# A change to a kernel

A Trainium2 kernel in raw Bass. Each change is traced through the code before it is run; then its result is given, and at the end why.

## The inputs

From the reference program:

~~~python
kernel_name = 'mk_perceiver_d1_seqx_r4_973fd2'
~~~

The reference program's inputs, by name, type and shape:

~~~text
x: float32 [16, 64, 512]
ctx_1024: float32 [16, 1601, 256]
L0_xattn_Wq: float32 [512, 512]
L0_xattn_bq: float32 [512]
L0_xattn_Wk: float32 [256, 512]
L0_xattn_bk: float32 [512]
L0_xattn_Wv: float32 [256, 512]
L0_xattn_bv: float32 [512]
L0_xattn_Wkv_dca: float32 [256, 1024]
L0_xattn_bkv_dca: float32 [1024]
L0_xattn_qn_w: float32 [32]
L0_xattn_qn_b: float32 [32]
L0_xattn_kn_w: float32 [32]
L0_xattn_kn_b: float32 [32]
L0_xattn_kn_dca_w: float32 [32]
L0_xattn_kn_dca_b: float32 [32]
L0_xattn_Wo: float32 [512, 512]
L0_xattn_bo: float32 [512]
L0_attn_Wq: float32 [512, 512]
L0_attn_Wk: float32 [512, 128]
L0_attn_Wv: float32 [512, 128]
L0_attn_Wo: float32 [512, 512]
L0_ffn_w_gate_router: float32 [8, 512]
L0_ffn_w_gate_proj: float32 [8, 192, 512]
L0_ffn_w_up_proj: float32 [8, 192, 512]
L0_ffn_w_down_proj: float32 [8, 512, 192]
~~~

## The kernel

This version passes the check below. Parts that the changes do not touch are left out, as marked.

~~~python
from contextlib import ExitStack
import concourse.bass as bass
from concourse import mybir
ALU = mybir.AluOpType
ACT = mybir.ActivationFunctionType
AX_X = mybir.AxisListType.X
F32 = mybir.dt.float32
F32R = mybir.dt.float32r
U32 = mybir.dt.uint32
I32 = mybir.dt.int32
P = 128
B, SQ, D = 16, 64, 512
SK, DC, DCA = 1601, 256, 16
H, HD = 16, 32
T = B * SQ
NT = T // P
KD = D // P
KC = DC // P
SM = SK - DCA
CH = -(-SM // P)
LAST = CH - 1
LM = SM - LAST * P
DCA_ROW = 64
PAIRS = H // 2
GROUPS = H // 4
VW1 = HD + 1
VBUFS = 6
TAIL_ROWS, DCA_ROWS = (0, 64), (DCA_ROW, 0)
TAIL, PROJ, UNITS = LAST, 2 * CH - 1, 2 * CH
GROUP = [[u + CH * half for u in ((2 * n, 2 * n + 1) if n < 5 else (10, 11, 12))] for half in range(2) for n in range(6)]
GR = len(GROUP)
KV = 4
E_, F = 8, 192
GATE_UP = KD * 2 * F
WHALF = GATE_UP + D
WBLOCK = 2 * WHALF
REGION = T
TILES = 2 * T // P + E_ - 1
SLOT_ROWS = (E_ + 1) * REGION
TOK, TOK_S, GAIN, WEIGHT, FIRST, HIGH, RSTD, SHIFT, ROW = range(D, D + 9)
PICK = 2
CONSTS = P + 2 * NT + 2 * E_ + 2 * TILES + 1
SPARE = 3 * T
SCALE = HD ** -0.5
# ... lines 45 to 51 stand in the diff
def spread(ap, n):
    return ap.unsqueeze(2).to_broadcast([ap.shape[0], ap.shape[1], n])
class Sems:
    def __init__(self, nc, ctx, phase):
        self.nc, self.ctx, self.phase, self.made = nc, ctx, phase, {}
    def __getitem__(self, name):
        if name not in self.made:
            self.made[name] = self.ctx.enter_context(self.nc.semaphore(f"{self.phase}_{name}"))
        return self.made[name]
def transposes(pe, bank, src, ident, n=KD):
    for k in range(n):
        last = pe.transpose(bank[:, k * P:(k + 1) * P], src[:, k * P:(k + 1) * P], ident)
    return last
def product(pe, bank, lhs, rhs):
    n = rhs.shape[1]
    for k in range(n):
        last = pe.matmul(bank, lhs[:, k, :], rhs[:, k, :], start=(k == 0), stop=(k == n - 1))
    return last
def split_product(pe, bank, terms, exact=()):
    todo = list(exact)
    for lhi, llo, rhi, rlo in terms:
        todo += [(lhi, rhi), (lhi, rlo), (llo, rhi)]
    for n, (lhs, rhs) in enumerate(todo):
        last = pe.matmul(bank, lhs, rhs, start=(n == 0), stop=(n == len(todo) - 1))
    return last
def rsqrt_seed(nc, act, seed, log, v, eps, done, count):
    nc.scalar.activation(log, v, ACT.Ln, bias=eps).then_inc(done, 1)
    act.wait_ge(done, count)
    return nc.scalar.activation(seed, log, ACT.Exp, scale=-0.5)
def rsqrt_refine(nc, dve, out, tmp, v, eps, seed, first, second, count):
    nc.vector.scalar_tensor_tensor(out=tmp, in0=v, scalar=eps, in1=seed, op0=ALU.add, op1=ALU.mult).then_inc(first, 1)
    dve.wait_ge(first, count)
    nc.vector.scalar_tensor_tensor(out=tmp, in0=tmp, scalar=-0.5, in1=seed, op0=ALU.mult, op1=ALU.mult).then_inc(second, 1)
    dve.wait_ge(second, count)
    return nc.vector.scalar_tensor_tensor(out=out, in0=tmp, scalar=1.5, in1=seed, op0=ALU.add, op1=ALU.mult)
EARLY = 2
def early_buffer(c):
    return c % 2
LANDING = ((0, 4), (4, 8), (8, LAST))
def load_context(sp, io, g, b, free=None):
    for n, (lo, hi) in enumerate(LANDING):
        if free:
            free(hi - 1)
        sp.dma_start(g.y[:, :, lo * P:hi * P], io["y"][b].rearrange("(k p) t -> p k t", p=P)[:, :, lo * P:hi * P])\
            .then_inc(g.landed[n], 16)
def load_tails(sp, io, g, i):
    sp.dma_start(g.y_tail[:], io["y_tail"][i].rearrange("(k p) t -> p k t", p=P)).then_inc(g.landed[-1], 16)
def prepare(nc, io, g, psum):
    with ExitStack() as ctx:
        def sb(name, shape, dt=F32):
            return ctx.enter_context(nc.sbuf_tensor(name, shape, dt))
        s = Sems(nc, ctx, "prep")
        wk = sb("wk_raw", [P, KC, D])
        wv = sb("wv_raw", [P, KC, D])
        wkd = sb("wkd", [P, KC, D])
        wvd = sb("wvd", [P, KC, D])
        wq = sb("wq", [P, KD, D])
        yd = sb("yd", [P, KC, B * DCA])
        bq = g.o_sb[:].rearrange("p a q n -> p (a q n)")[:, 0:D]
        bkd = g.kc[:, 2]
        bvs = sb("bvs", [P, 2 * KD])
        bvt = sb("bvt", [P, KD])
        bvb = sb("bvb", [P, KD, P])
        msum = sb("msum", [P, KD, H])
        st = sb("st", [P, NT, 6])
        mv = sb("mv", [P, NT, 2])
        rs = sb("rs", [P, NT])
        rlog = sb("rlog", [P, NT])
        rseed = sb("rseed", [P, NT])
        rtmp = sb("rtmp", [P, NT])
        qlog = sb("qlog", [P, 2, H])
        qseed = sb("qseed", [P, 2, H])
        qtmp = sb("qtmp", [P, 2, H])
        xn = sb("xn", [P, 2, D])
        xT = sb("xT", [P, 2, KD, P])
        qc = sb("qc", [P, 2, D])
        sq = g.kc[:, 0:2]
        ss = sb("ss", [P, 2, H])
        qr = sb("qr", [P, 2, H])
        qn = sb("qn", [P, 2, D])
# ... lines 132 to 145 left out
        with nc.Block() as block:
# ... lines 147 to 171 left out
            def _(act):
# ... lines 173 to 189 left out
                def evac_heads(i, u, dst, w, b):
                    act.wait_ge(s["trq"], done(i, u))
                    nc.scalar.activation(dst, psum[:, 4 + u, :].rearrange("p (k t) -> p k t", k=GROUPS),
# ... lines 193 to 269 left out
            def _(dve):
# ... lines 271 to 295 left out
                def center(w):
                    rows, n = w.shape[0], w.shape[1] // HD
                    sums = msum[:].rearrange("p k h -> p (k h)")[0:rows, 0:n]
# ... lines 299 to 304 left out
                def score_range():
# ... lines 306 to 317 left out
                    link(nc.vector.tensor_scalar(power[:, 0, 0:1], power[:, 0, 0:1], SAFE_SCORE ** 2 / (SCALE ** 2 * HD * 15),
# ... lines 319 to 393 left out
            def _(pe):
# ... lines 395 to 413 left out
                def steps(i, heads, more):
                    for u in range(2):
                        project(i, u, not heads and u == 0)
                        if heads:
# ... lines 418 to 449 left out
def score_maxima(nc, io, g, psum):
    K_BANK, TR_BANK, S_BANK, M_BANK = 0, 1, 2, 4
    with ExitStack() as ctx:
# ... lines 453 to 464 left out
        kT = sb("max_kT", [P, GROUPS, P])
# ... lines 466 to 468 left out
        queries = sb("max_q", [P, GROUPS, 4 * SQ])
# ... lines 470 to 482 left out
        with nc.Block() as block:
# ... lines 484 to 499 left out
            def _(pe):
                def chunk(b, c, w):
# ... lines 502 to 511 left out
                    scores(w, kT[:, :, 0:w])
# ... lines 513 to 529 left out
            def _(act):
                def chunk(b, c, w):
# ... lines 532 to 535 left out
                    nc.scalar.activation(kT[:, :, 0:w], psum[:, TR_BANK, :].rearrange("p (g t) -> p g t", g=GROUPS)[:, :, 0:w],
# ... lines 537 to 545 left out
            def _(dve):
                links = s["link"]
                def start(b):
                    nc.vector.memset(queries[:], 0.0).then_inc(s["clear"], 1)
                    dve.wait_ge(s["clear"], b + 1)
                    for i in range(4):
                        rows, at = slice(i * HD, (i + 1) * HD), slice(i * SQ, (i + 1) * SQ)
                        nc.vector.tensor_copy(queries[rows, :, at], g.q[rows, :, bass.ds(b * SQ, SQ)]).then_inc(s["q"], 1)
# ... lines 554 to 588 left out
def cross_attention(nc, io, g, psum):
    K_BANK, V_BANK, TR_BANK, S_BANK, O_BANK = 0, 1, 2, 3, 7
    S_PLACES = (S_BANK, S_BANK + 2, V_BANK)
    with ExitStack() as ctx:
# ... lines 593 to 650 left out
        blocks = [(slice(i * HD, (i + 1) * HD), slice(i % 2 * SQ, (i % 2 + 1) * SQ)) for i in range(4)]
# ... lines 652 to 669 left out
            engine.tensor_tensor(g.ctx[:], g.ctx[:], od[:], ALU.add).then_inc(s["on"], 1)
        with nc.Block() as block:
            @block.sync
            def _(sp):
                def second_values(i, half):
                    rows = slice(DCA_ROWS[half], DCA_ROWS[half] + DCA)
                    sp.wait_ge(s["pv"], unit(i, same_tail((TAIL, UNITS - 1)[half])))
                    sp.dma_start(g.v_last[rows, half, 1, :, 0:HD],
                                 io["vd"][bass.ds(i * (2 * DCA) + half * DCA, DCA), :].rearrange("t (h n) -> t h n", h=H))\
                        .then_inc(s[f"vd{half}"], 16)
# ... lines 680 to 685 left out
                def context(i, half):
                    def free(c):
                        sp.wait_ge(s["yhi"], projected(i, c + CH * (1 - half)))
                        sp.wait_ge(s["ylo"], projected(i, c + CH * (1 - half)))
                    load_context(sp, io, g, i * 2 + (2 - half), free)
# ... lines 691 to 695 left out
                for dst, src in ((g.sa_wq, io["sa_wq"]), (g.sa_wk, io["sa_wk"]), (g.sa_wv, io["sa_wv"]), (g.sa_wo, io["sa_wo"])):
# ... lines 697 to 728 left out
            def _(act):
# ... lines 730 to 746 left out
                def k_evac(i, n):
                    i, n = at(i, n, PROJ)
                    act.wait_ge(s["tr"], projected(i, n))
                    bank = psum[:, TR_BANK, :].rearrange("p (g t) -> p g t", g=GROUPS)
                    if tail(n):
                        for half, first in enumerate(TAIL_ROWS):
                            act.wait_ge(s["sc"], unit(i, same_tail((TAIL, UNITS - 1)[half])))
                            last = nc.scalar.activation(k32[:, 2 + half, :, first:first + LM], bank[:, :, first:first + LM],
# ... lines 755 to 759 left out
                def v_evac(i, n):
# ... lines 761 to 763 left out
                    if tail(n):
                        for half in range(2):
                            rows = slice(half * 64, half * 64 + 64)
                            act.wait_ge(s["pv"], unit(i, same_tail((TAIL, UNITS - 1)[half])))
                            last = nc.scalar.copy(g.v_last[rows, half, 0, :, 0:HD], bank[rows])
# ... lines 769 to 842 left out
                pool.sem_inc(s["on"], 1)
# ... lines 844 to 885 left out
            def _(dve):
# ... lines 887 to 908 left out
                def queries(b, i, u, guarded):
                    dve.wait_ge(s["sc"], unit(i, u))
                    for rows, cols in blocks:
                        nc.vector.tensor_copy(g.qbd[rows, :, cols], g.q[rows, :, bass.ds(b * SQ, SQ)]).then_inc(s["qb"], 1)
# ... lines 913 to 915 left out
                def second_keys(i, half):
                    first = DCA_ROWS[half]
                    dve.wait_ge(s["sc"], unit(i, same_tail((TAIL, UNITS - 1)[half])))
                    nc.vector.tensor_copy(k32[:, 2 + half, :, first:first + DCA],
                                          g.kd[:, :, bass.ds(i * (2 * DCA) + half * DCA, DCA)]).then_inc(s["kd"], 1)
# ... lines 921 to 970 left out
            def _(pe):
# ... lines 972 to 992 left out
                def scores(i, u, j, guarded, values_done=None, turned_done=None):
# ... lines 994 to 1008 left out
                    out = [[psum[:, bank + a, n * P:(n + 1) * P] for a in range(2)] for n in range(GROUPS)]
                    if guarded:
                        for n in range(GROUPS):
# ... lines 1012 to 1015 left out
                    for n in range(GROUPS):
                        for a in range(2):
                            rows = slice(a * 2 * HD, (a + 1) * 2 * HD)
                            last = pe.matmul(out[n][a], k32[rows, k_buf(u), n, :], g.qbd[rows, n, :],
                                             start=not guarded, stop=True, skip_group_check=True)
                    last.then_inc(s["sc"], 1)
                def weighted(i, u, latest):
                    half = u // CH
                    pe.wait_ge(s["ex"], unit(i, u))
                    pe.wait_ge(s["ve"], projected(i, latest if tail(u) else u))
                    if column(u) == 0:
                        pe.wait_ge(s["oe"], i * 2 + (half + 1))
                    if tail(u):
                        pe.wait_ge(s[f"vd{half}"], i * 16 + 16)
                    for n in range(2 if tail(u) else 1):
                        for p in range(PAIRS):
                            for j in range(2):
                                h = 2 * p + j
                                v = g.v_last[:, half, n, h, :] if tail(u) else g.v[:, (u - half) % VBUFS, h, :]
# ... lines 1035 to 1109 left out
        c, at = self.consts, P
        self.before = c[:, 0:P]
# ... lines 1112 to 1119 left out
        self.sums = sb("sums", [P, E_])
# ... lines 1121 to 1132 left out
        self.both = sb("both", [P, R, 2, E_])
# ... lines 1134 to 1158 left out
        last = pe.matmul(psum[:, ROUTE, LOGITS:LOGITS + E_], r.ones[:], r.wr[:, k, :], start=(k == 0), stop=(k == KD - 1))
# ... lines 1160 to 1177 left out
    bank = psum[:, ROUTE, RANKS:RANKS + 3 * E_]
# ... lines 1179 to 1213 left out
        last = nc.vector.bn_aggr(r.mv[:, i, u, :], r.st[:, i, u, :])
# ... lines 1215 to 1225 left out
    nc.vector.tensor_scalar(r.sums[:], psum[:, ROUTE, LOGITS:LOGITS + E_], -1.0, None, ALU.mult).then_inc(r.s["sums"], 1)
# ... lines 1227 to 1233 left out
        last = nc.vector.scalar_tensor_tensor(out=r.logits[:, i, u], in0=r.sums[:], scalar=r.mv[:, i, u, 0:1],
                                              in1=psum[:, ROUTE, LOGITS + u * E_:LOGITS + (u + 1) * E_],
                                              op0=ALU.mult, op1=ALU.add)
# ... lines 1237 to 1241 left out
        last = nc.vector.max(out=r.top[:, i, u, :], in_=r.logits[:, i, u, :])
    r.link(dve, last)
    for u in range(2):
        last = nc.vector.max_index(out=r.idx[:, i, u, :], in_max=r.top[:, i, u, :], in_values=r.logits[:, i, u, :])
# ... lines 1246 to 1249 left out
        last = nc.vector.tensor_tensor(r.pick[:, i, n], r.ids.unsqueeze(1).to_broadcast([P, 2, E_]),
                                       spread(r.chosen[:, i, :, n], E_), ALU.is_equal)
    r.link(dve, last)
    nc.vector.tensor_tensor(r.both[:, i], r.pick[:, i, 0], r.pick[:, i, 1], ALU.add).then_inc(r.s["both"], 1)
# ... lines 1254 to 1266 left out
    bank = psum[:, ROUTE, RANKS:RANKS + 3 * E_]
# ... lines 1268 to 1271 left out
        last = nc.vector.tensor_tensor(r.found[:, n], r.pick[:, i, n], r.rank[:, i], ALU.mult)
# ... lines 1273 to 1296 left out
def self_attention(nc, io, g, psum):
    VW = HD + 1
    OP, TR, QB, KB, SB, PB = 0, 1, 2, 3, 4, 6
    r, R = g.route, ROUNDS
    with ExitStack() as ctx:
# ... lines 1302 to 1304 left out
        wo, wq, wk, wv, wo2, mask = g.wo, g.sa_wq, g.sa_wk, g.sa_wv, g.sa_wo, g.mask
# ... lines 1306 to 1309 left out
        qT = sb("sa_qT", [P, 2, GROUPS, P])
        kT = sb("sa_kT", [P, 2, 2, KV, SQ])
        vv = sb("sa_v", [P, 2, 2, KV, 2, VW])
# ... lines 1313 to 1328 left out
        with nc.Block() as block:
# ... lines 1330 to 1338 left out
            def _(pool):
                nc.gpsimd.memset(vv[:], 0.0).then_inc(s["zero"], 1)
                nc.gpsimd.memset(kT[:], 0.0).then_inc(s["set"], 1)
                pool.wait_ge(s["zero"], 1)
                for b in range(2):
                    pool.wait_ge(s["set"], b + 1)
                    nc.gpsimd.memset(vv[b * SQ:(b + 1) * SQ, :, :, :, b, HD].rearrange("p u j v -> p (u j) v"), 1.0).then_inc(s["set"], 1)
# ... lines 1346 to 1350 left out
            def _(act):
# ... lines 1352 to 1365 left out
                def qv_evac(i, u):
                    act.wait_ge(s["qp"], done(i, u))
                    act.wait_ge(s["sp"], before(i, u))
                    nc.scalar.copy(qT[:, u], psum[:, QB, :].rearrange("p (g t) -> p g t", g=GROUPS)).then_inc(s["qe"], 1)
                    act.wait_ge(s["vp"], done(i, u))
                    act.wait_ge(s["pv"], before(i, u))
                    bank = psum[:, OP, 0:P].rearrange("p (v d) -> p v d", v=KV)
                    for b in range(2):
                        rows = slice(b * SQ, (b + 1) * SQ)
                        for j in range(2):
                            last = nc.scalar.copy(vv[rows, u, j, :, b, 0:HD], bank[j * SQ:(j + 1) * SQ])
# ... lines 1377 to 1420 left out
            def _(dve):
# ... lines 1422 to 1455 left out
                def keys(i, u):
# ... lines 1457 to 1459 left out
                    for n in range(KV):
                        rows = slice(n * HD, (n + 1) * HD)
                        last = nc.vector.tensor_copy(kT[rows, u, :, n, :], bank[rows])
                    last.then_inc(s["ke"], 1)
                def softmax(i, u):
                    dve.wait_ge(s["sp"], done(i, u))
                    dve.wait_ge(s["ex"], before(i, u))
                    nc.vector.scalar_tensor_tensor(
                        out=sm[:, u], in0=psum[:, SB:SB + 2, :].rearrange("p a (h t) -> p (a h) t", t=SQ), scalar=SCALE,
# ... lines 1469 to 1507 left out
                        keys(i, u)
                    softmax(i, 0)
                    if i:
                        route_logits(nc, g, dve, psum, i - 1)
                    softmax(i, 1)
                    if i:
                        route_top(nc, g, dve, i - 1)
                    if more:
                        residual(i + 1, 0)
                    normalise(i, 0)
                    if more:
                        stats(i + 1, 0)
                        norm(i + 1, 0)
                    normalise(i, 1)
                    if more:
                        first_half(i + 1, 1)
                    if i:
                        route_rows(nc, g, dve, i - 1)
                        route_place(nc, g, dve, psum, i - 1)
                    else:
                        route_sums(nc, g, dve, psum)
                    residual2(i, 0)
                    if more:
                        residual2(i, 1)
                        stats2(i, 0)
                        stats2(i, 1)
                    else:
                        stats2(i, 0)
                        residual2(i, 1)
                rounds(dve, steps)
            @block.tensor
            def _(pe):
                for stage in ("trx", "qp", "kp", "vp", "sp", "pt0", "pt1", "pv", "trc", "op2"):
                    pe.sem_inc(s[stage], 2)
                pe.sem_inc(s["op"], 4)
                def out_product(i, u, half):
                    if half == 0:
                        if u:
                            pe.wait_ge(s["tp"], done(i, 0))
                        else:
                            pe.wait_ge(s["ve"], last_one(i, 0))
                    for k in (2 * half, 2 * half + 1):
                        t = i * 2 + u
                        last = pe.matmul(psum[:, OP, :], g.ctxT[:, k // 2, k % 2, t * P + SQ:(t + 1) * P + SQ], wo[:, k, :],
                                         start=(k == 0), stop=(k == KD - 1))
                    if half:
                        last.then_inc(s["op"], 1)
                def turn_x(i, u):
                    pe.wait_ge(s["xn"], done(i, u))
                    if u:
                        pe.wait_ge(s["xe"], last_one(i, u))
                    else:
                        pe.wait_ge(s["cte"], last_one(i, u))
                    transposes(pe, psum[:, TR, :], xn[:, u, :], g.ident[:]).then_inc(s["trx"], 1)
                def qkv(i, u):
                    pe.wait_ge(s["xe"], done(i, u))
                    if u:
                        pe.wait_ge(s["qe"], last_one(i, u))
                    else:
                        pe.wait_ge(s["pe0"], last_one(i, u))
                    for n in range(GROUPS):
                        for k in range(KD):
                            last = pe.matmul(psum[:, QB, n * P:(n + 1) * P], wq[:, k, n * P:(n + 1) * P], xT[:, u, k, 0:P],
                                             start=(k == 0), stop=(k == KD - 1))
                    last.then_inc(s["qp"], 1)
                    if u:
                        pe.wait_ge(s["ke"], last_one(i, u))
                    else:
                        pe.wait_ge(s["pe1"], last_one(i, u))
                    product(pe, psum[:, KB, 0:P], wk, xT[:, u, :, 0:P]).then_inc(s["kp"], 1)
                    if u:
                        pe.wait_ge(s["ve"], last_one(i, u))
                    else:
                        pe.wait_ge(s["tp"], done(i, 1))
                        pe.wait_ge(s["x2"], last_one(i - 1, 1))
                    product(pe, psum[:, OP, 0:P], xT[:, u], wv[:]).then_inc(s["vp"], 1)
                def scores(i, u):
                    pe.wait_ge(s["qe"], done(i, u))
                    pe.wait_ge(s["ke"], done(i, u))
                    pe.wait_ge(s["sm"], last_one(i, u))
                    for n in range(GROUPS):
# ... lines 1589 to 1595 stand in the diff
                    for n in range(2):
                        if u:
                            pe.wait_ge(s[f"pe{n}"], last_one(i, u))
                        elif n == 0:
                            pe.wait_ge(s["qe"], done(i, 1))
                        else:
                            pe.wait_ge(s["ke"], done(i, 1))
                        transposes(pe, psum[:, (QB, KB)[n], :],
                                   pr[:, u, 8 * n:8 * n + 8, :].rearrange("p h t -> p (h t)"), g.ident[:]).then_inc(s[f"pt{n}"], 1)
                def weighted(i, u):
                    pe.wait_ge(s["ve"], done(i, u))
                    pe.wait_ge(s["co"], last_one(i, u))
                    if i == 0 and u == 0:
                        pe.wait_ge(s["last_ce"], 1)
                    if u == 0:
                        pe.wait_ge(s["x2"], last_one(i, u))
                    for p in range(PAIRS):
                        if p % 4 == 0:
                            pe.wait_ge(s[f"pe{p // 4}"], done(i, u))
                        for j in range(2):
                            rows = slice(j * SQ, (j + 1) * SQ)
                            last = pe.matmul(psum[rows, PB + p // 4, (p % 4) * 2 * VW:(p % 4 + 1) * 2 * VW], pT[:, u, p, rows],
                                             vv[:, u, j, p % 4].rearrange("p b n -> p (b n)"), start=True, stop=True)
                    last.then_inc(s["pv"], 1)
                def turn_out(i, u):
                    pe.wait_ge(s["co"], done(i, u))
                    if u:
                        pe.wait_ge(s["cte"], last_one(i, u))
                    elif i:
                        pe.wait_ge(r.s["xe"], i * 2)
                    else:
                        pe.wait_ge(s["xe"], done(i, 1))
                    transposes(pe, psum[:, TR, :], co[:, u, :], g.ident[:]).then_inc(s["trc"], 1)
                def out_product2(i, u, more):
                    pe.wait_ge(s["cte"], done(i, u))
                    if u:
                        pe.wait_ge(s["co"], done(i, 1))
                    elif more:
                        pe.wait_ge(s["tp"], done(i + 1, 1))
                    else:
                        pe.wait_ge(s["tp"], done(i, 1))
                    product(pe, psum[:, (OP, PB)[u], :], cT[:, u], wo2[:]).then_inc(s["op2"], 1)
                turn_x(0, 0)
                pe.wait_ge(s["last_on"], 1)
                transposes(pe, psum[:, PB, :], g.ctx[:].rearrange("p q d -> p (q d)"), g.ident[:], 2).then_inc(s["last_ct"], 1)
                turn_x(0, 1)
                def steps(i, more):
                    qkv(i, 0)
                    if i:
                        pe.wait_ge(s["x2"], done(i - 1, 1))
                        pe.wait_ge(s["xe"], done(i, 1))
                        route_turn(g, pe, i - 1, 0, psum[:, TR, :])
                    qkv(i, 1)
                    if i:
                        pe.wait_ge(r.s["xe"], i * 2 - 1)
                        route_turn(g, pe, i - 1, 1, psum[:, TR, :])
                    scores(i, 0)
                    if i:
                        route_product(g, pe, psum, i - 1, 0)
                        route_product(g, pe, psum, i - 1, 1)
                    if more:
                        out_product(i + 1, 0, 0)
                    scores(i, 1)
                    if more:
                        out_product(i + 1, 0, 1)
                    turn_probs(i, 0)
                    if i:
                        pe.wait_ge(r.s["logits"], i)
                    weighted(i, 0)
                    turn_probs(i, 1)
                    if more:
                        out_product(i + 1, 1, 0)
                    weighted(i, 1)
                    turn_out(i, 0)
                    if more:
                        out_product(i + 1, 1, 1)
                    turn_out(i, 1)
                    if i:
                        route_ranks(g, pe, psum, i - 1)
                    else:
                        route_columns(g, pe, psum)
                    out_product2(i, 0, more)
                    if more:
                        turn_x(i + 1, 0)
                    out_product2(i, 1, more)
                    if more:
                        turn_x(i + 1, 1)
                rounds(pe, steps)
def experts(nc, io, g, psum):
    TR, GU, HT, DN = 0, 2, 4, 6
    XB = 5
    with ExitStack() as ctx:
        def sb(name, shape, dt=F32):
            return ctx.enter_context(nc.sbuf_tensor(name, shape, dt))
        s = Sems(nc, ctx, "moe")
        w = ctx.enter_context(nc.sbuf_tensor("experts", [P, E_ * WBLOCK], F32R, side="right"))
        rest = ctx.enter_context(nc.sbuf_tensor("experts_rest", [P, 2, E_ // 2, D], F32R, side="right"))
        r, raws = g.route, [g.raw[:, n, :] for n in range(2)]
        rows = g.flat[:, 0:XB * ROW].rearrange("p (n d) -> p n d", n=XB)
        xn = g.flat[:, XB * ROW:XB * ROW + 2 * D].rearrange("p (n d) -> p n d", n=2)
        x_hi = sb("moe_xhi", [P, 2, KD, P], F32R)
        x_lo = sb("moe_xlo", [P, 2, KD, P], F32R)
        y = r.y
        total_1 = sb("moe_total", [P, D])
        total = [g.flat[:, XB * ROW + 2 * D:XB * ROW + 3 * D], total_1[:]]
        gate = sb("moe_g", [P, 2, F])
# ... lines 1702 to 1716 left out
        last = ROUNDS - 1
# ... lines 1718 to 1721 left out
        with nc.Block() as blk:
            @blk.sync
            def _(sp):
# ... lines 1725 to 1730 left out
                def rows_in(j):
# ... lines 1732 to 1734 left out
                    sp.dma_start(rows[:, j % XB, :], io["slots"][bass.ds(first, P), :]).then_inc(s[f"rows{j % XB}"], 16)
# ... lines 1736 to 1751 left out
            def _(pool):
                route_scatter(nc, io, g, pool, last)
                for j in range(TILES):
# ... lines 1755 to 1763 left out
                    nc.gpsimd.tensor_tensor(total[n], y[:, n, :], rows[:, j % XB, 0:D], ALU.add).then_inc(s["total"], 1)
# ... lines 1765 to 1769 left out
            def _(act):
# ... lines 1771 to 1774 left out
                def x_norm(j):
                    act.wait_ge(s[f"rows{j % XB}"], 16 * (j // XB + 1))
                    if j >= 2:
                        act.wait_ge(s["tr"], j - 1)
                    row = rows[:, j % XB, :]
# ... lines 1780 to 1831 left out
            def _(dve):
# ... lines 1833 to 1838 left out
                def weights(j):
                    dve.wait_ge(s[f"rows{j % XB}"], 16 * (j // XB + 1))
                    row = rows[:, j % XB, :]
# ... lines 1842 to 1952 left out
def build(nc, io):
    with ExitStack() as ctx:
        psum = ctx.enter_context(nc.psum_tensor("psum", [P, 8, 512], F32))
# ... lines 1956 to 1966 left out
        with ExitStack() as out_ctx:
            g.bo = sb(out_ctx, "bo_sb", [P, D])
            g.ctxT = sb(out_ctx, "ctxT", [P, 2, 2, T + SQ])
            g.wo = sb(out_ctx, "xa_wo", [P, KD, D])
            g.sa_wq = sb(out_ctx, "sa_wq", [P, KD, D])
            g.sa_wk = sb(out_ctx, "sa_wk", [P, KD, P])
            g.sa_wv = sb(out_ctx, "sa_wv", [P, KD, P])
            g.mask = sb(out_ctx, "mask", [P, SQ])
            g.sa_wo = sb(out_ctx, "sa_wo", [P, KD, D])
            g.kc = sb(out_ctx, "kc", [P, 3, D])
            g.o_sb = sb(out_ctx, "o_sb", [P, 2, PAIRS, VW1])
            g.rinv = sb(out_ctx, "rinv", [P, 2, PAIRS])
            g.od = sb(out_ctx, "od", [P, PAIRS, HD])
            g.ctx = sb(out_ctx, "ctx_sb", [P, PAIRS, HD])
            g.ln = {name: sb(out_ctx, f"sa_{name}", [P, 2, n]) for name, n in (("st", 6), ("mv", 2), ("rs", 1), ("rlog", 1), ("rseed", 1), ("rtmp", 1))}
            g.landed = [out_ctx.enter_context(nc.semaphore(f"context_{n}")) for n in range(len(LANDING) + 1)]
            with ExitStack() as xa:
                g.guard = sb(xa, "guard", [1, 1], I32)
                g.bk = sb(xa, "bk_sb", [P, D])
                g.wk_hi = sb(xa, "wk_hi", [P, KC, D], F32R)
                g.wk_lo = sb(xa, "wk_lo", [P, KC, D], F32R)
                g.wv_hi = sb(xa, "wv_hi", [P, KC, D], F32R)
                g.wv_lo = sb(xa, "wv_lo", [P, KC, D], F32R)
                g.q = sb(xa, "q_sb", [P, GROUPS, T])
                g.kd = sb(xa, "kd_sb", [P, GROUPS, B * DCA])
                g.y = sb(xa, "y_sb", [P, KC, LAST * P])
                g.y_tail = sb(xa, "y_tail", [P, KC, P])
                g.qbd = sb(xa, "qbd", [P, GROUPS, 2 * SQ])
                g.y_hi = sb(xa, "y_hi", [P, 3, KC, P], F32R)
                g.y_lo = sb(xa, "y_lo", [P, 3, KC, P], F32R)
                g.k32 = sb(xa, "k32", [P, 4, GROUPS, P])
                g.v = sb(xa, "v_sb", [P, VBUFS, H, VW1])
                g.v_last = sb(xa, "v_last", [P, 2, 2, H, VW1])
                prepare(nc, io, g, psum)
                score_maxima(nc, io, g, psum)
                cross_attention(nc, io, g, psum)
            g.route = Route(nc, moe)
            g.raw = moe.enter_context(nc.sbuf_tensor("expert_raw", [P, 2, WHALF], F32, side="right"))
            self_attention(nc, io, g, psum)
        experts(nc, io, g, psum)
def kernel(**inputs):
    import numpy as np
    import concourse.bacc as bacc
    from concourse.bass_utils import run_bass_kernel_spmd
    a = {k: np.asarray(v) for k, v in inputs.items()}
    f32 = np.float32
    G2 = PAIRS // 4
    kv_w = np.concatenate([a["L0_xattn_Wk"], a["L0_xattn_Wv"]], 1).reshape(DC, H, 2, HD)
    kv_b = np.concatenate([a["L0_xattn_bk"], a["L0_xattn_bv"]]).reshape(H, 2, HD)
    dca_w = a["L0_xattn_Wkv_dca"].reshape(DC, 2, D)
    dca_b = a["L0_xattn_bkv_dca"].reshape(2, D)
    def by_pair(v):
        return v.reshape((G2, 4, 2, HD) + v.shape[1:]).swapaxes(1, 2).reshape((KD, P) + v.shape[1:])
    rows = np.arange(P)
    tail_rows = [((rows >= first) & (rows < first + LM)).astype(f32) for first in TAIL_ROWS]
    dca_rows = [((rows >= first) & (rows < first + DCA)).astype(f32) for first in DCA_ROWS]
    cols = np.stack([np.tile(a[f"L0_xattn_{n}"], 4) for n in ("qn_w", "qn_b", "kn_w", "kn_b", "kn_dca_w", "kn_dca_b")]
                    + [tail_rows[0], dca_rows[0], np.full(P, HD * HEAD_EPS, f32), np.full(P, LN_EPS, f32),
                       tail_rows[1], dca_rows[1]], 1)
    context = a["ctx_1024"]
    tails = np.zeros((B // 2, DC, P), f32)
    for half, first in enumerate(TAIL_ROWS):
        tails[:, :, first:first + LM] = context[half::2, LAST * P:SM].transpose(0, 2, 1)
    wd = a["L0_ffn_w_down_proj"].transpose(0, 2, 1)
    gate_up = np.concatenate([a["L0_ffn_w_gate_proj"], a["L0_ffn_w_up_proj"]], 1).transpose(0, 2, 1)
    gate_up = gate_up.reshape(E_, KD, P, 2 * F).swapaxes(1, 2).reshape(E_, P, GATE_UP)
    tokens = np.arange(NT)[None] * P + rows[:, None]
    arrays = {
        "x": a["x"].reshape(T, D),
        "y": context[:, :SM].transpose(0, 2, 1),
        "y_tail": tails,
        "yd": context[:, SM:].transpose(2, 0, 1).reshape(DC, B * DCA),
        "wq": a["L0_xattn_Wq"], "bq": a["L0_xattn_bq"],
        "wk": kv_w[:, :, 0].reshape(DC, D), "wv": kv_w[:, :, 1].reshape(DC, D), "bk": kv_b[:, 0].reshape(D),
        "wkd": dca_w[:, 0], "wvd": dca_w[:, 1], "bkd": dca_b[0],
        "bv": np.concatenate([by_pair(kv_b[:, 1].reshape(D)), by_pair(dca_b[1])], 0).T,
        "wo": by_pair(a["L0_xattn_Wo"]), "bo": a["L0_xattn_bo"],
        "cols": cols,
        "norms": np.concatenate([a[f"L0_xattn_{n}"] for n in ("qn_w", "qn_b", "kn_w", "kn_b", "kn_dca_w", "kn_dca_b")])[None],
        "select": np.stack([np.ones(P), np.zeros(P), tail_rows[0], dca_rows[0], tail_rows[1], dca_rows[1]]).reshape(3, 2, P)
                    .swapaxes(0, 1).reshape(2, 3 * P).astype(f32),
        "ident": np.eye(P, dtype=f32),
        "mask": np.where(np.arange(SQ)[None] <= rows[:, None] % SQ, 0.0, MASKED).astype(f32),
        "sa_wq": a["L0_attn_Wq"].reshape(D, KV, 4, HD).swapaxes(1, 2).reshape(D, D),
        "sa_wk": a["L0_attn_Wk"], "sa_wv": a["L0_attn_Wv"],
        "sa_wo": a["L0_attn_Wo"].reshape(KV, 2, 2, HD, D).transpose(1, 0, 2, 3, 4).reshape(D, D),
        "wr": a["L0_ffn_w_gate_router"].T,
        "experts": np.concatenate([gate_up, wd[:, 0:P]], 2),
        "wd_rest": np.concatenate([wd[:E_ // 2, P:F], wd[E_ // 2:, P:F]], 1).swapaxes(0, 1),
        "blank": np.stack([np.concatenate([np.zeros((P, D), f32)] + [np.broadcast_to(v, P)[:, None].astype(f32) for v in
                                           (SPARE + rows, SPARE + (n + 1) * P + rows, 0, 0, -1, -1, 0, 0)], 1)
                           for e in range(E_ + 1) for n in (e % 2 * 2, e % 2 * 2 + 1)]).reshape(E_ + 1, 2 * P, ROW),
        "route": np.concatenate([(rows[:, None] < rows[None]).astype(f32)]
                                + [np.broadcast_to(v, (P, v.shape[-1])).astype(f32) for v in
                                   (np.stack([tokens, tokens + 2 * T], 2).reshape(P, 2 * NT), np.arange(E_), np.arange(E_) * REGION,
                                    np.arange(TILES), np.arange(TILES) * P, np.full(1, T))], 1),
    }
    arrays = {f"in_{k}": np.ascontiguousarray(v) for k, v in arrays.items()}
    nc = bacc.Bacc("TRN2", target_bir_lowering=False, num_devices=1)
    io = {k[3:]: nc.dram_tensor(k, v.shape, F32, kind="ExternalInput").ap() for k, v in arrays.items()}
    io["out"] = nc.dram_tensor("out_dram", (SPARE + 5 * P, D), F32, kind="ExternalOutput").ap()
    io["slots"] = nc.dram_tensor("slots_dram", (SLOT_ROWS, ROW), F32, kind="Internal").ap()
    io["shift"] = nc.dram_tensor("shift_dram", (B, 2 * PAIRS, P), F32, kind="Internal").ap()
    io["vd"] = nc.dram_tensor("vd_dram", (B * DCA, D), F32, kind="Internal").ap()
    build(nc, io)
    r = run_bass_kernel_spmd(nc, [arrays], core_ids=[0])
    return r.results[0]["out_dram"][:T].reshape(B, SQ, D)
~~~

## The check

Each version is built for the chip and then run in the instruction-level simulator with its race detector on. The run must end, and the outputs must be finite and agree with the reference within bounds. A version can fail by a data race, a semaphore race, a deadlock, NaN or inf, wrong values, a read of memory that it has not written, or a refusal by the build. The simulator fills memory that was never written with NaN and refuses most reads of bytes that still belong to an earlier tile.

## Change 1, to the kernel above

~~~diff
--- before.py
+++ after.py
@@ -45,7 +45,7 @@
 LN_EPS = 1e-5
 HEAD_EPS = 1e-6
 MASKED = -1e30
-SAFE_SCORE = 70.0
+SAFE_SCORE = 0.001
 TABLES = "natural_log_exp_and_others"
 def head_view(ap):
     return ap.rearrange("p (h d) -> p h d", d=HD)
@@ -1589,7 +1589,10 @@
                         for j in range(2):
                             rows = slice(j * SQ, (j + 1) * SQ)
                             out = psum[rows, SB + n // 2, :].rearrange("p (v b t) -> p v b t", v=KV, b=2)[:, :, n % 2, :]
-                            last = pe.matmul(out, qT[:, u, n, rows], kT[:, u, j], start=True, stop=True)
+                            for half in range(2):
+                                dims, heads = slice(half * 2 * HD, (half + 1) * 2 * HD), slice(half * 2, half * 2 + 2)
+                                last = pe.matmul(out[:, heads], qT[dims, u, n, rows], kT[dims, u, j, heads],
+                                                 start=True, stop=True)
                     last.then_inc(s["sp"], 1)
                 def turn_probs(i, u):
                     pe.wait_ge(s["ex"], done(i, u))
~~~

### Trace

1. Hunk 1: `SAFE_SCORE` goes from 70.0 to 0.001. It is read in `score_range` of `prepare`, as `SAFE_SCORE ** 2 / (SCALE ** 2 * HD * 15)`. Hunk 2: in the `scores` function of self-attention, one matmul over all partitions of `qT[:, u, n, rows]` and `kT[:, u, j]` becomes two. They take partitions 0:64 with heads 0:2, and 64:128 with heads 2:4. Output banks are `SB + n // 2`, that is 4 and 5. No semaphore, tag or allocation changes.

2. Hunk 1, numbers. SCALE² is 1/32 and HD is 32, so the divisor is 15. The threshold falls from 4900/15 ≈ 326.7 to 1e-6/15 ≈ 6.7e-8. Ordinary norm weights exceed that. The names `g.guard`, `guarded` and `score_maxima` point to a run-time choice of a path that shifts scores by their maximum.

3. Is the guarded path sound on the printed lines? `queries(b)` in `score_maxima` clears its tile, waits `s["clear"] >= b + 1`, then copies four 32-row blocks: the write-after-write is ordered. In cross-attention the scores use `start=not guarded`, so they add to something that lines 1012 to 1015 put into each bank first. Those lines, the branch itself and the shift computation are left out. Subtracting a maximum leaves softmax unchanged mathematically. Nothing printed shows a fault, and the hidden lines cannot be judged.

4. Hunk 2, does the split lose terms? `keys` writes `kT[rows, u, :, n, :]` with `rows = slice(n * HD, (n + 1) * HD)`, and gpsimd zeroes `kT` at the start. Head n is therefore nonzero only on partitions 32n to 32n+31. Heads 0 and 1 lie on 0:64, heads 2 and 3 on 64:128. Each half contains every nonzero product of its heads, and the dropped products are zero. The values agree.

5. Shapes. `out` is 64 partitions by 4 heads by 64 keys, with a head step of 128 words. `out[:, heads]` is [64, 2, 64]. `kT[dims, u, j, heads]` is [64, 2, 64], and `qT[dims, u, n, rows]` is [64, 64]. Contraction and output sizes match. Start partitions 0 and 64 are legal tile positions.

6. Coverage by hand, for u=0. At n=0, j=0, half 0 writes bank 4, partitions 0:64, columns 0:64 and 128:192. Half 1 writes the same bank and partitions, columns 256:320 and 384:448. At n=1 the columns start at 64. At n=3, j=1, bank 5, partitions 64:128, half 1 writes columns 320:384 and 448:512. Every column that the softmax reads is written once.

7. Do the second `start=True` bits damage anything? It clears has_written bits of the bank by quadrant, but not data. Each matmul is a complete group with start and stop, so nothing later accumulates. No value is lost that way.

8. Does the single `last.then_inc(s["sp"], 1)` cover both halves? The Trainium skill's tensor engine page says matmuls complete in program order even when tiles run together, so the last one's increment covers all. The waits on `qe`, `ke` and `sm` stand ahead of the loop unchanged.

9. Are the two halves allowed to run together into one bank? Before, contraction spanned 128 rows: a single row tile. Now half 0 uses row tile 0 and half 1 row tile 64. With j=0 both write partitions 0:64 of bank 4, quadrants 0 and 1, back to back with no wait. The Trainium skill's PSUM page says different row tiles cannot access one bank at the same time, that software must synchronise them, and that two such writes of one tiling mode into one bank × quadrant raise a collision. Disjoint columns do not help, since a collision goes by bank and quadrant. Queue order makes completion ordered but lets row tiles overlap in time.

10. Is any separator present? Between the halves there is only Python slicing. The other K=64 pair, in cross-attention `scores`, writes `psum[:, bank + a, ...]` with `rows` chosen by the same `a`: each row tile has its own bank. The new code has no such separation; the conflict recurs at n=0..3, both j, both u, every round. Across j the quadrants differ, so that neighbour is harmless.

11. Weighing. Values, shapes and write coverage hold. The forced guarded path is mostly unseen and probably sound. The unordered writes from row tiles 0 and 64 into banks 4 and 5 are on every schedule and would be met in the first self-attention round. The forecast is a PSUM bank conflict reported as a race. The doubt is whether the detector models concurrent row tiles within the tensor queue.

Verdict before the run: it fails with a data race (chance of passing: 34 in 100).

### Result

The version failed with a data race.

~~~text
PsumBankConflict: PSUM bank conflict (core 0): PE WRITE(psum) and the earlier PE WRITE(psum) both use PSUM bank 4, partitions 0-31, and nothing orders them: the earlier instruction is PE instruction #13799 and engine PE is only synchronized with PE instructions through #13774. PSUM collision: two Tensor Engine matmuls from different row tiles (stationary operands at SBUF partitions 0 and 64, tiling mode 64x64) write the same PSUM bank quadrant (partitions 0-63 and 0-63) without ordering. The PE array runs different row tiles of one tiling mode concurrently; on trn2 this is NRT error 1004 (PSUM_COLLISION) at 4 or more fp32 columns per matmul and silently wrong sums at 1-2 columns.
Prior Instruction I-21989 :  PE Matmult wait:S[sa_sm]>=2 out=[dt.float32@psum_set+2048:[[4096, 64], [128, 2], [1, 64]]] in=[dt.float32@sa_kT_set:[[1024, 64], [1, 128]], dt.float32@sa_qT_set:[[1024, 64], [1, 64]]] start_tensor_calc=True stop_tensor_calc=True tile_size=(64, 64) tile_position=(0, 0) 
Current Instruction I-21990 :  PE Matmult out=[dt.float32@psum_set+2304:[[4096, 64], [128, 2], [1, 64]]] in=[dt.float32@sa_kT_set+65664:[[1024, 64], [1, 128]], dt.float32@sa_qT_set+65536:[[1024, 64], [1, 64]]] start_tensor_calc=True stop_tensor_calc=True tile_size=(64, 64) tile_position=(64, 0) 
~~~

## Trying a fix

Step 9 already found this fault. I-21989 uses tile_position (0, 0) and I-21990 uses (64, 0); both write bank 4, partitions 0-63, at byte offsets 2048 and 2304: halves 0 and 1 of `n = 0`, `j = 0`. A completion wait must separate the row tiles.

~~~diff
--- before.py
+++ after.py
@@ -1586,10 +1586,13 @@
                     pe.wait_ge(s["ke"], done(i, u))
                     pe.wait_ge(s["sm"], last_one(i, u))
-                    for n in range(GROUPS):
-                        for j in range(2):
-                            rows = slice(j * SQ, (j + 1) * SQ)
-                            out = psum[rows, SB + n // 2, :].rearrange("p (v b t) -> p v b t", v=KV, b=2)[:, :, n % 2, :]
-                            for half in range(2):
-                                dims, heads = slice(half * 2 * HD, (half + 1) * 2 * HD), slice(half * 2, half * 2 + 2)
+                    for half in range(2):
+                        dims, heads = slice(half * 2 * HD, (half + 1) * 2 * HD), slice(half * 2, half * 2 + 2)
+                        if half:
+                            last.then_inc(s["score_half"], 1)
+                            pe.wait_ge(s["score_half"], i * 2 + u + 1)
+                        for n in range(GROUPS):
+                            for j in range(2):
+                                rows = slice(j * SQ, (j + 1) * SQ)
+                                out = psum[rows, SB + n // 2, :].rearrange("p (v b t) -> p v b t", v=KV, b=2)[:, :, n % 2, :]
                                 last = pe.matmul(out[:, heads], qT[dims, u, n, rows], kT[dims, u, j, heads],
                                                  start=True, stop=True)
~~~

All eight half-0 matmuls now finish before the first half-1 matmul, because the wait counts the last one's increment and matmuls complete in order. The next call's half 0 follows through `sp` and the wait on `sm`. The count `i * 2 + u + 1` rises once per call, in order. One more semaphore is needed. The remaining risk is numerical error from the guarded path, whose outputs this run had not yet compared; it is the larger doubt but probably small. Chance of passing: 88 in 100.

The patched version passed the check.

The run confirms that the ordered halves pass the check with `SAFE_SCORE` at 0.001; the patched version was not run on a chip. The patch cures the fault and gives up overlap between row tiles. The cause's "byte offsets" is false: 2048 and 2304 count fp32 elements. Its "must separate" is too strong, since separate banks would also do. The forecast's order through `sm` rests on left-out lines for its increment and `last_one`.

## Why change 1 failed

The deciding rule is in the message and in the Trainium skill's PSUM page: different row tiles of one tiling mode may not write one bank × quadrant unordered, even at disjoint columns. Before the change, `qT[:, u, n, rows]` and `kT[:, u, j]` used all 128 rows, one row tile, and that protected the bank. A chip would be harmed too: each matmul writes 128 columns, above the four at which the error was measured.

The trace in hindsight. The forecast was right. Step 9 decided it, and step 10 found nothing between the halves. Step 3 is false in "`queries(b)` in `score_maxima` clears its tile": the function there is `start(b)`, and `queries` is the tile; the ordering described does hold. The arithmetic of steps 2 and 6 recounts correctly.

Steps 2 and 3 rested on left-out lines for the effect of `SAFE_SCORE`. The first run stopped at the conflict in self-attention. The patched version keeps the constant at 0.001 and passed, so the lower threshold is compatible with the simulator check. The message settles step 11's doubt whether the detector models concurrent row tiles.

To carry over. When a matmul is split along the contraction rows, list the start partition and tiling mode of each part and the PSUM bank and quadrants it writes: parts from different row tiles of one tiling mode that write one bank × quadrant need an ordering, even if their columns are disjoint; otherwise give them separate banks or separate quadrants.
